# A change to a kernel

A Trainium2 kernel in Tile for eight cores. Each change is traced through the code before it is run; then its result is given, and at the end why.

## The inputs

From the reference program:

~~~python
kernel_name = 'mk_cond_resid_d2_seqx_r4_062244'
~~~

The reference program's inputs, by name, type and shape, before any split over the cores:

~~~text
x: bfloat16 [8, 512, 256]
cond_1024: bfloat16 [8, 256]
L0_cond_Wx: bfloat16 [256, 1024]
L0_cond_Wh: bfloat16 [256, 1024]
L0_cond_b: bfloat16 [1024]
L1_cond_w_W: bfloat16 [512, 512]
L1_cond_w_b: bfloat16 [512]
L1_cond_wx_W: bfloat16 [256, 256]
L1_cond_wx_b: bfloat16 [256]
L1_cond_wh_W: bfloat16 [256, 256]
L1_cond_wh_b: bfloat16 [256]
~~~

## The kernel

This version passes the check below.

~~~python
from contextlib import ExitStack
import numpy as np
from concourse import bass, mybir
from concourse.masks import make_identity
BF = mybir.dt.bfloat16
F32 = mybir.dt.float32
I32 = mybir.dt.int32
ACT = mybir.ActivationFunctionType
ALU = mybir.AluOpType
AX = mybir.AxisListType
ET = mybir.EngineType
T, D = 512, 256
L = 8
N = T // L
SWEEPS = 3
G0 = 3
TOL = 2.0 ** -8
GROUPS = [list(range(8))]
def input_shard_spec():
    return {
        "x": (("core_a", "core_b", "hbm"), None, None),
        "cond_1024": (("core_a", "core_b", "hbm"), None),
    }
def kernel(tc, ins, outs):
    nc = tc.nc
    out = outs[0]
    x, cond = ins["x"], ins["cond_1024"]
    with ExitStack() as es:
        pool = es.enter_context(tc.sbuf_pool(name="const", bufs=1))
        sb = es.enter_context(tc.sbuf_pool(name="work", bufs=3))
        ps = es.enter_context(tc.psum_pool(name="ps", bufs=1))
        xt = pool.tile([128, 4, D], BF, name="xt")
        wx0 = pool.tile([128, 2, 1024], BF, name="wx0")
        wh0 = pool.tile([128, 2, 1024], BF, name="wh0")
        w1 = pool.tile([128, 4, 512], BF, name="w1")
        wx1 = pool.tile([128, 2, 256], BF, name="wx1")
        wh1 = pool.tile([128, 2, 256], BF, name="wh1")
        rowsA = pool.tile([128, 128], BF, name="rowsA")
        rowsB = pool.tile([128, 128], BF, name="rowsB")
        ct = pool.tile([128, 2], BF, name="ct")
        idt = pool.tile([128, 128], BF, name="idt")
        warm = pool.tile([128, 1], F32, name="warm")
        zeros = pool.tile([128, 128], BF, name="zeros")
        nc.vector.memset(rowsA[:], 0.0)
        nc.vector.memset(zeros[:], 0.0)
        make_identity(nc, idt[:])
        nc.gpsimd.memset(rowsB[:], 0.0)
        row = lambda a: a.rearrange("(m p) -> m p", p=128)
        with tc.manual_schedule(engines={ET.SP, ET.Activation}):
            def columns(w, n, m, e):
                cols = slice(m * 128, e * 128)
                nc.sync.dma_start(out=w[:, :, cols], in_=ins[n].rearrange("(k p) m -> p k m", p=128)[:, :, cols])
            nc.scalar.activation(warm[:], zeros[:, 0:1], ACT.Sigmoid)
            xj = x[0].rearrange("(p j) d -> p j d", j=4)
            nc.sync.dma_start(out=xt[:, 0:2], in_=xj[:, 0:2])
            columns(wx0, "L0_cond_Wx", 6, 8)
            nc.sync.dma_start(out=rowsA[0:8, :], in_=row(ins["L0_cond_b"]))
            columns(wx0, "L0_cond_Wx", 0, 2)
            columns(wx0, "L0_cond_Wx", 4, 6)
            nc.sync.dma_start(out=xt[:, 2:4], in_=xj[:, 2:4])
            columns(wx0, "L0_cond_Wx", 2, 4)
            for m, e in ((6, 8), (0, 4), (4, 6)):
                columns(wh0, "L0_cond_Wh", m, e)
            nc.sync.dma_start(out=rowsB[0:4, :], in_=row(ins["L1_cond_w_b"]))
            nc.sync.dma_start(out=rowsB[4:6, :], in_=row(ins["L1_cond_wh_b"]))
            nc.sync.dma_start(out=rowsB[6:8, :], in_=row(ins["L1_cond_wx_b"]))
            nc.sync.dma_start(out=w1[:], in_=ins["L1_cond_w_W"].rearrange("(k p) m -> p k m", p=128))
            nc.sync.dma_start(out=wx1[:], in_=ins["L1_cond_wx_W"].rearrange("(k p) m -> p k m", p=128))
            nc.sync.dma_start(out=wh1[:], in_=ins["L1_cond_wh_W"].rearrange("(k p) m -> p k m", p=128))
        with nc.allow_non_contiguous_dma(reason="256 values"):
            nc.gpsimd.dma_start(out=ct[:], in_=cond[0].rearrange("(k p) -> p k", p=128))
        ones = pool.tile([128, 1], BF, name="ones")
        nc.gpsimd.memset(ones[:], 1.0)
        xT = pool.tile([128, 2, L, N], BF, name="xT")
        xW = pool.tile([128, L, 8, N], BF, name="xW")
        ind = pool.tile([128, 8, 128], BF, name="ind")
        HB, GH, CB = ([None] + [pool.tile([128, 2, N + 2], BF, name=f"{n}{p}") for p in range(1, SWEEPS + 1)]
                      for n in ("HB", "GH", "CB"))
        START, END = slice(1, N + 1), slice(2, N + 2)
        PIECES = [(0, 2), (2, 1), (3, 1), (4, 1), (5, 1), (6, 1), (7, 1)]
        Y = [pool.tile([n * N, D], BF, name=f"Y{s}") for s, n in PIECES]
        every = [pool.tile([n * N, 8, D], BF, name=f"every{s}") for s, n in PIECES]
        bA = pool.tile([128, 8], F32, name="bA")
        mx = pool.tile([1, 1], F32, name="mx")
        mxs = pool.tile([1, 8], F32, name="mxs")
        sl = lambda m: slice(m * 128, (m + 1) * 128)
        GATE = {"g": 6, "i": 0, "f": 2, "o": 4}
        def mm(dst, w, rhs):
            nc.tensor.matmul(dst, w, rhs, start=False, stop=True, skip_group_check=True)
        def inject(dst, src, w=None):
            nc.tensor.matmul(dst, idt[:] if w is None else w, src, start=True, stop=False, skip_group_check=True)
        with tc.manual_schedule(engines={ET.PE, ET.Activation, ET.DVE, ET.Pool}):
            nc.vector.tensor_copy(ind[:], idt[:, 0:8].unsqueeze(2).to_broadcast([128, 8, 128]))
            for p in range(1, SWEEPS + 1):
                nc.gpsimd.memset(CB[p][:, :, 1:2], 0.0)
            ys = [pool.tile([128, 2, 2, N], BF, name=f"y{s}") for s, n in PIECES[:-1]]
            lasts = {n: pool.tile([128, 2, 2, N], BF, name=f"last_{n}") for n in ("x2", "zh", "ut")}
            for y in [*ys[1:], *lasts.values()]:
                nc.gpsimd.memset(y[:, :, 1], 0.0)
            wt = ps.tile([128, 128], F32, name="wt", tag="o")
            for i in range(18):
                nc.tensor.matmul(wt[:], zeros[:], zeros[:], start=True, stop=True)
            tps, halves = {}, (slice(0, 2), slice(2, 4))
            def x_turn(i):
                if i == 1:
                    both = ps.tile([128, 2, 2, 128], BF, name="tp1", tag="t")
                for k in range(2):
                    tps[i, k] = both[:, k] if i == 1 else ps.tile([128, 2, 128], BF, name=f"tp0{k}", tag="gi"[k])[:]
                    for j in range(2):
                        nc.tensor.transpose(tps[i, k][:, j], xt[:, 2 * i + j, k * 128:(k + 1) * 128], idt[:])
            def x_copy(i, engines, ks=(0, 1), hss=(0, 1)):
                js = halves[i]
                for hs in hss:
                    for k in ks:
                        eng = nc.vector.tensor_copy if engines[k] == "v" else nc.scalar.copy
                        eng(xT[:, k, hs * 4 + js.start:hs * 4 + js.stop, :],
                            tps[i, k].rearrange("p j (c h) -> p h j c", h=2)[:, hs])
            x_turn(0)
            x_copy(0, "vs")
            blocks = {}
            def x_bias(key, quarter, ms, tag):
                if key not in blocks:
                    blocks[key] = ps.tile([128, 4, 2, N], F32, name="pt", tag=tag), quarter, ms[0]
                pt, _, m0 = blocks[key]
                inject(pt[:, ms[0] - m0:ms[-1] + 1 - m0], ind[:, ms[0]:ms[-1] + 1, :], rowsA[:])
            def x_part(key, quarter, ms, tag, bias=True):
                if bias:
                    x_bias(key, quarter, ms, tag)
                elif key not in blocks:
                    blocks[key] = ps.tile([128, 4, 2, N], F32, name="pt", tag=tag), quarter, ms[0]
                pt, _, m0 = blocks[key]
                st = slice(2 * quarter, 2 * quarter + 2)
                for m in ms:
                    for k in range(2):
                        nc.tensor.matmul(pt[:, m - m0], wx0[:, k, sl(m)], xT[:, k, st, :],
                                         start=(bias is False and k == 0), stop=(k == 1), skip_group_check=True)
            def evac(eng, key, e=slice(0, 2), ms=slice(0, 4)):
                pt, quarter, m0 = blocks[key]
                if isinstance(ms, int):
                    ms = slice(0, ms)
                n = ms.stop - ms.start
                dst = xW[:, 2 * quarter + e.start:2 * quarter + e.stop, m0 + ms.start:m0 + ms.stop, :].rearrange("p s m c -> p m s c")
                src = pt[:, ms, e, :]
                if eng == "b":
                    bias = bA[:, m0 + ms.start:m0 + ms.stop].unsqueeze(2).unsqueeze(3).to_broadcast([128, n, e.stop - e.start, N])
                    nc.vector.tensor_tensor(dst, src, bias, ALU.add)
                elif eng == "sb":
                    for m in range(n):
                        col = m0 + ms.start + m
                        nc.scalar.activation(dst[:, m], src[:, m], ACT.Identity, bias=bA[:, col:col + 1])
                else:
                    (nc.vector.tensor_copy if eng == "v" else nc.scalar.copy)(dst, src)
            E0, E1 = slice(0, 1), slice(1, 2)
            IF, OG = range(0, 4), range(4, 8)
            def beside(tick, place):
                match tick, place:
                    case 0, "c":
                        evac("v", "g", E1, 2)
                        x_copy(1, "vv", [0], [0])
                    case 0, "th":
                        evac("s", "o", E1, 2)
                        evac("s", "if", E1, slice(2, 4))
                    case 0, "h":
                        nc.vector.tensor_copy(bA[:], bt[:])
                        x_copy(1, "vv", [0], [1])
                        x_copy(1, "vv", [1])
                        evac("v", "g", E0, 2)
                    case 1, "so":
                        evac("s", "if", E0)
                    case 1, "pe":
                        x_part("og1", 1, OG, "t", bias=False)
                        x_part("if1", 1, IF, "QP")
                    case 1, "c":
                        evac("b", "og1", E0)
                    case 1, "th":
                        evac("s", "if1", E0, slice(0, 2))
                        evac("s", "if1", E0, slice(2, 4))
                    case 1, "h":
                        evac("v", "o", E0, 2)
                        evac("b", "og1", E1)
                    case 2, "so":
                        evac("s", "if1", E1)
                    case 2, "pe":
                        x_part("if2", 2, IF, "R", bias=False)
                        x_part("og2", 2, OG, "z", bias=False)
                    case 2, "h":
                        evac("b", "if2", E0)
                        evac("b", "og2", E0)
                    case 3, "pe":
                        x_part("og3", 3, OG, "QP", bias=False)
                        x_part("if3", 3, (0, 1), "t")
                    case 3, "c":
                        evac("b", "if2", E1)
                    case 3, "th":
                        evac("sb", "og3", ms=slice(0, 2))
                    case 3, "h":
                        evac("b", "og2", E1)
                        evac("b", "og3", ms=slice(2, 4))
                    case 4, "z":
                        x_part("if3", 3, (2, 3), "t")
                    case 5, "so":
                        evac("s", "if3", E0)
                    case 6, "so":
                        evac("s", "if3", E1)
                        for B in (*HB[1:], *GH[1:]):
                            nc.gpsimd.tensor_copy(B[:, :, 1:2], ct[:].unsqueeze(2))
            def inject_gate(n, s):
                bank = ps.tile([128, 2, N], F32, name=f"p{n}", tag=n)
                inject(bank[:], xW[:, s, GATE[n]:GATE[n] + 2, :])
                return bank
            def inject_r():
                R = ps.tile([128, 2, N], F32, name="R", tag="R")
                inject(R[:], ind[:, 0:2, 0:N], rowsB[:])
                return R
            tile = lambda name: sb.tile([128, 2, N], BF, name=name)
            steps = []
            st = (None, None, None)
            for p in range(SWEEPS):
                if p > 0:
                    st = tuple(B[p][:, :, START] for B in (HB, CB, GH))
                for s in range(L):
                    if s == L - 1:
                        new = tuple(B[p + 1][:, :, END] for B in (HB, CB, GH))
                    else:
                        new = tuple(tile(n)[:] for n in ("hn", "cn", "gn"))
                    if p == 0 and s < G0:
                        new = (new[0], new[1], None)
                    steps.append((s, st, new, p == SWEEPS - 1, p > 0 or s >= G0))
                    st = new
            gap = {i: (B, sb.tile([128, 2, N - 1], BF, name=f"dd{i}"), sb.tile([128, 2, N - 1], BF, name=f"d2{i}"))
                   for i, B in enumerate((HB, CB, GH))}
            def gap_diff(i):
                B, dd, _ = gap[i]
                nc.vector.tensor_tensor(dd[:], B[SWEEPS - 1][:, :, 2:N + 1], B[SWEEPS][:, :, 2:N + 1], ALU.subtract)
            def gap_square(i):
                _, dd, d2 = gap[i]
                nc.vector.tensor_tensor(d2[:], dd[:], dd[:], ALU.mult)
            HELD = len(PIECES) - 3
            def store(eng, q):
                s, n = PIECES[q]
                for e in range(n):
                    eng.dma_start(out=out.rearrange("r (c s) d -> s c r d", s=L)[s + e], in_=every[q][e * N:(e + 1) * N])
            def send(cc, q):
                inc = cc.remote_dma_broadcast_einops(every[q][:], Y[q][:], remote_sem=cc.sems[q], repeat="R p d -> S p R d")
                cc.wait_inc(cc.sems[q], inc, acquire=[every[q][:]])
                if q != HELD:
                    store(nc.sync, q)
            gt0 = {}
            x_bias("g", 0, (6, 7), "QP")
            x_bias("if", 0, (0, 1), "R")
            for key, n, ms, tag in (("g", "g", (6, 7), "QP"), ("if", "i", (0, 1), "R"), ("o", "o", (4, 5), "z")):
                x_part(key, 0, ms, tag, bias=True if n == "o" else None)
                gt0[n] = tile(f"s{n}")
                nc.scalar.activation(gt0[n][:], blocks[key][0][:, 0:2, 0, :], ACT.Tanh if n == "g" else ACT.Sigmoid)
                if n == "i":
                    evac("s", "if", E1, 2)
            x_turn(1)
            bt = ps.tile([128, 8], BF, name="bt", tag="o")
            nc.tensor.transpose(bt[:], rowsA[0:8, :], idt[:8, :8])
            x_part("if", 0, (2, 3), "R")
            nt = len(steps)
            with tc.collective(replica_groups=GROUPS, shared_outs=[e[:] for e in every] + [mxs[:]], sems=len(PIECES) + 1) as cc:
                banks = x2 = pend = R = None
                copies, parts = [], [None, None]
                def product(dst, w, rhs):
                    for m in range(2):
                        for k in range(2):
                            mm(dst[:, m], w(k, m), rhs[:, k])
                RX, RG = (lambda k, m: w1[:, k, sl(m)]), (lambda k, m: w1[:, 2 + k, sl(m)])
                ZX, ZG = (lambda k, m: w1[:, k, sl(2 + m)]), (lambda k, m: w1[:, 2 + k, sl(2 + m)])
                QG, PX = (lambda k, m: wh1[:, k, sl(m)]), (lambda k, m: wx1[:, k, sl(m)])
                def emit_y(s, between=lambda: None):
                    q = next(i for i, (a, n) in enumerate(PIECES) if a + n - 1 == s) if any(a + n - 1 == s for a, n in PIECES) else None
                    if q is None:
                        between()
                        return
                    n = PIECES[q][1]
                    tp = ps.tile([128, D], BF, name="tpo", tag="f" if s == L - 2 else "t")
                    for k in range(2):
                        if k == 1:
                            between()
                        nc.tensor.transpose(tp[:, k * 128:(k + 1) * 128], ys[q][:, k], idt[:])
                    def copy():
                        (nc.vector.tensor_copy if s == L - 2 else nc.scalar.copy)(Y[q][:], tp[0:n * N])
                        send(cc, q)
                    copies.append(copy)
                for tick in range(nt):
                    gru = tick > 0 and steps[tick - 1][4]
                    s, (h, c, _), (hn, cn, _), _, _ = steps[tick]
                    if h is None:
                        gt = gt0
                    else:
                        gt = {}
                        for n in "gifo":
                            if n not in banks:
                                banks[n] = inject_gate(n, s)
                            product(banks[n], lambda k, m: wh0[:, k, sl(GATE[n] + m)], h)
                        for n in "gifo":
                            gt[n] = tile(f"s{n}")
                            nc.scalar.activation(gt[n][:], banks[n][:], ACT.Tanh if n == "g" else ACT.Sigmoid)
                    while copies:
                        copies.pop()()
                    beside(tick, "so")
                    if pend is not None:
                        pend()
                        pend = None
                    beside(tick, "pe")
                    if c is None:
                        nc.vector.tensor_tensor(cn, gt["i"][:], gt["g"][:], ALU.mult)
                    else:
                        t1, t2 = tile("t1"), tile("t2")
                        nc.vector.tensor_tensor(t1[:], gt["i"][:], gt["g"][:], ALU.mult)
                        nc.vector.tensor_tensor(t2[:], gt["f"][:], c, ALU.mult)
                        nc.vector.tensor_tensor(cn, t1[:], t2[:], ALU.add)
                    beside(tick, "c")
                    if gru:
                        s1, (_, _, g), (_, _, gn), emit, _ = steps[tick - 1]
                        if R is None:
                            R = inject_r()
                        product(R, RX, x2)
                        QP = ps.tile([128, 4, N], F32, name="QP", tag="QP")
                        inject(QP[:], ind[:, 4:8, 0:N], rowsB[:])
                        product(QP[:, 2:4], PX, x2)
                        if g is not None:
                            product(R, RG, g)
                            product(QP, QG, g)
                        Z = ps.tile([128, 2, N], F32, name="Z", tag="z")
                        inject(Z[:], ind[:, 2:4, 0:N], rowsB[:])
                        product(Z, ZX, x2)
                        if g is not None:
                            product(Z, ZG, g)
                        beside(tick, "z")
                        rr = tile("rr")
                        nc.scalar.activation(rr[:], R[:], ACT.Sigmoid)
                        R = None
                    th = tile("th")
                    nc.scalar.activation(th[:], cn, ACT.Tanh)
                    beside(tick, "th")
                    if gru:
                        z = tile("z")
                        nc.scalar.activation(z[:], Z[:], ACT.Sigmoid)
                        rq = tile("rq")
                        nc.vector.tensor_tensor(rq[:], rr[:], QP[:, 0:2], ALU.mult)
                    def add_rq():
                        mm(QP[:, 2:4], idt[:], rq[:])
                    if gru and tick == G0 + 1:
                        add_rq()
                    if tick + 1 < nt:
                        banks = {n: inject_gate(n, steps[tick + 1][0]) for n in {0: "gi", 1: "g"}.get(tick, "gifo")}
                    if gru:
                        R = inject_r()
                    if tick > 1 and steps[tick - 2][3]:
                        if tick == nt - 1:
                            add_rq()
                            emit_y(steps[tick - 2][0])
                        else:
                            emit_y(steps[tick - 2][0], add_rq)
                    elif gru and tick != G0 + 1:
                        add_rq()
                    nc.vector.tensor_tensor(hn, gt["o"][:], th[:], ALU.mult)
                    if steps[tick][4]:
                        x2n = tile("x2") if tick + 1 < nt else lasts["x2"][:, :, 0]
                        nc.vector.tensor_tensor(x2n[:, :], xT[:, :, s, :], hn, ALU.add)
                    beside(tick, "h")
                    if gru:
                        tm = tile("tm")
                        nc.scalar.activation(tm[:], QP[:, 2:4], ACT.Tanh)
                        u = tile("u")
                        nc.vector.tensor_scalar(u[:], z[:], -1.0, 1.0, ALU.mult, ALU.add)
                        zh = None
                        if g is not None:
                            zh = tile("zh")
                            nc.vector.tensor_tensor(zh[:], z[:], g, ALU.mult)
                        def pend(u=u, tm=tm, zh=zh, gn=gn, x2=x2, s1=s1, emit=emit):
                            if zh is None:
                                nc.vector.tensor_tensor(gn, u[:], tm[:], ALU.mult)
                                return
                            ut = tile("ut")
                            nc.vector.tensor_tensor(ut[:], u[:], tm[:], ALU.mult)
                            parts[:] = zh, ut
                            nc.vector.tensor_tensor(gn, zh[:], ut[:], ALU.add)
                            if emit:
                                q = [i for i, (a, n) in enumerate(PIECES) if a <= s1][-1]
                                first, n = PIECES[q]
                                (nc.vector if s1 == L - 2 else nc.gpsimd).tensor_tensor(ys[q][:, :, s1 - first], x2[:, :], gn, ALU.add)
                    if steps[tick][4]:
                        x2 = x2n
                while copies:
                    copies.pop()()
                pend()
                _, (_, _, g), (_, _, gn), _, _ = steps[-1]
                product(R, RX, x2)
                P, Q, Z = (ps.tile([128, 2, N], F32, name=n, tag=t) for n, t in (("P", "o"), ("Q", "QP"), ("Z", "z")))
                inject(P[:], ind[:, 6:8, 0:N], rowsB[:])
                product(R, RG, parts[0])
                inject(Q[:], ind[:, 4:6, 0:N], rowsB[:])
                product(R, RG, parts[1])
                rr, z, rq, tm, u = (tile(n) for n in ("rr", "z", "rq", "tm", "u"))
                nc.scalar.activation(rr[:], R[:], ACT.Sigmoid)
                product(P, PX, x2)
                product(Q, QG, g)
                inject(Z[:], ind[:, 2:4, 0:N], rowsB[:])
                product(Z, ZX, x2)
                product(Z, ZG, g)
                nc.scalar.activation(z[:], Z[:], ACT.Sigmoid)
                gap_diff(0)
                gap_diff(1)
                nc.vector.tensor_tensor(rq[:], rr[:], Q[:], ALU.mult)
                emit_y(L - 2)
                yt = [ps.tile([128, 128], F32, name=f"yt{k}", tag="gi"[k]) for k in range(2)]
                for k in range(2):
                    nc.tensor.matmul(yt[k][:], lasts["x2"][:, k], idt[:], start=True, stop=False, skip_group_check=True)
                mm(P[:], idt[:], rq[:])
                nc.scalar.activation(tm[:], P[:], ACT.Tanh)
                gap_square(0)
                copies.pop()()
                nc.vector.tensor_scalar(u[:], z[:], -1.0, 1.0, ALU.mult, ALU.add)
                zh, ut = (lasts[n][:, :, 0] for n in ("zh", "ut"))
                nc.vector.tensor_tensor(zh, z[:], g, ALU.mult)
                for k in range(2):
                    mm(yt[k][:], lasts["zh"][:, k], idt[:])
                nc.vector.tensor_tensor(ut, u[:], tm[:], ALU.mult)
                for k in range(2):
                    mm(yt[k][:], lasts["ut"][:, k], idt[:])
                nc.vector.tensor_tensor(gn, zh, ut, ALU.add)
                nc.scalar.copy(Y[-1][:, 0:128], yt[0][0:N])
                store(nc.scalar, HELD)
                nc.vector.tensor_copy(Y[-1][:, 128:], yt[1][0:N])
                send(cc, len(PIECES) - 1)
                gap_diff(2)
                gap_square(1)
                gap_square(2)
                sums = ps.tile([1, 3, N - 1], F32, name="sums", tag="t")
                for i in range(3):
                    for k in range(2):
                        nc.tensor.matmul(sums[:, i], ones[:], gap[i][2][:, k], start=(k == 0), stop=(k == 1), skip_group_check=True)
                nc.vector.tensor_reduce(mx[:], sums[:], AX.XY, ALU.max)
                inc = cc.remote_dma_broadcast_einops(mxs[:], mx[:], remote_sem=cc.sems[-1], repeat="R p f -> S p (R f)")
                cc.wait_inc(cc.sems[-1], inc, acquire=[mxs[:]])
            top = pool.tile([1, 1], F32, name="top")
            nc.vector.tensor_reduce(top[:], mxs[:], AX.X, ALU.max)
            v = nc.values_load(top[0:1, 0:1].bitcast(I32), min_val=0, max_val=2 ** 31 - 1)
            with tc.If(v > int(np.float32(D * TOL ** 2).view(np.int32)), preferred_fallthrough_block=False):
                xo = pool.tile([128, 2, T], BF, name="xo")
                wo = pool.tile([128, 8, T], BF, name="wo")
                yo = pool.tile([128, 2, T], BF, name="yo")
                nc.vector.tensor_copy(xo[:].rearrange("p k (c s) -> p k s c", s=L), xT[:])
                for m in range(8):
                    nc.vector.tensor_copy(wo[:, m].rearrange("p (c s) -> p s c", s=L), xW[:, :, m])
                one = lambda name, n=2: pool.tile([128, n, 1], BF, name=name)
                h, c, g = one("h1"), one("c1"), one("g1")
                nc.vector.tensor_copy(h[:], HB[1][:, :, 1:2])
                nc.vector.tensor_copy(g[:], HB[1][:, :, 1:2])
                nc.vector.memset(c[:], 0.0)
                xi, wi, gs, gg, t1, t2, th, x2, fu, rq, tm, dl, yi = (
                    one(f"o{i}", n) for i, n in enumerate((2, 8, 6, 2, 2, 2, 2, 2, 4, 2, 2, 2, 2)))
                with tc.For_i(0, T, 1) as i:
                    nc.vector.tensor_copy(xi[:], xo[:, :, bass.ds(i, 1)])
                    nc.vector.tensor_copy(wi[:], wo[:, :, bass.ds(i, 1)])
                    A = ps.tile([128, 8, 1], F32, name="A", tag="i")
                    inject(A[:], wi[:])
                    for m in range(8):
                        for k in range(2):
                            mm(A[:, m], wh0[:, k, sl(m)], h[:, k])
                    nc.scalar.activation(gs[:], A[:, 0:6], ACT.Sigmoid)
                    nc.scalar.activation(gg[:], A[:, 6:8], ACT.Tanh)
                    nc.vector.tensor_tensor(t1[:], gs[:, 0:2], gg[:], ALU.mult)
                    nc.vector.tensor_tensor(t2[:], gs[:, 2:4], c[:], ALU.mult)
                    nc.vector.tensor_tensor(c[:], t1[:], t2[:], ALU.add)
                    nc.scalar.activation(th[:], c[:], ACT.Tanh)
                    nc.vector.tensor_tensor(h[:], gs[:, 4:6], th[:], ALU.mult)
                    nc.vector.tensor_tensor(x2[:], xi[:], h[:], ALU.add)
                    G = ps.tile([128, 8, 1], F32, name="G", tag="R")
                    inject(G[:], ind[:, :, 0:1], rowsB[:])
                    for m in range(2):
                        for k in range(2):
                            mm(G[:, 4 + m], wh1[:, k, sl(m)], g[:, k])
                            mm(G[:, 6 + m], wx1[:, k, sl(m)], x2[:, k])
                            for j in (m, 2 + m):
                                mm(G[:, j], w1[:, k, sl(j)], x2[:, k])
                                mm(G[:, j], w1[:, 2 + k, sl(j)], g[:, k])
                    nc.scalar.activation(fu[:], G[:, 0:4], ACT.Sigmoid)
                    nc.vector.tensor_tensor(rq[:], fu[:, 0:2], G[:, 4:6], ALU.mult)
                    mm(G[:, 6:8], idt[:], rq[:])
                    nc.scalar.activation(tm[:], G[:, 6:8], ACT.Tanh)
                    nc.vector.tensor_tensor(dl[:], g[:], tm[:], ALU.subtract)
                    nc.vector.tensor_tensor(dl[:], dl[:], fu[:, 2:4], ALU.mult)
                    nc.vector.tensor_tensor(g[:], tm[:], dl[:], ALU.add)
                    nc.vector.tensor_tensor(yi[:], x2[:], g[:], ALU.add)
                    nc.vector.tensor_copy(yo[:, :, bass.ds(i, 1)], yi[:])
                again = [pool.tile([128, 8, D], BF, name=f"again{j}") for j in range(4)]
                for j in range(4):
                    tp = ps.tile([128, D], BF, name="tp2", tag="t")
                    for k in range(2):
                        nc.tensor.transpose(tp[:, k * 128:(k + 1) * 128], yo[:, k, j * 128:(j + 1) * 128], idt[:])
                    nc.scalar.copy(xt[:, j], tp[:])
                with tc.collective(replica_groups=GROUPS, shared_outs=[a[:] for a in again], sems=4) as cc:
                    for j in range(4):
                        inc = cc.remote_dma_broadcast_einops(again[j][:], xt[:, j], remote_sem=cc.sems[j], repeat="R p d -> S p R d")
                        cc.wait_inc(cc.sems[j], inc, acquire=[again[j][:]])
                        nc.sync.dma_start(out=out.rearrange("r (j p) d -> j p r d", j=4)[j], in_=again[j][:])
~~~

## The check

Each version is built for the chip and then run in the instruction-level simulator with its race detector on. The run must end, and the outputs must be finite and agree with the reference within bounds. A version can fail by a data race, a semaphore race, a deadlock, NaN or inf, wrong values, a read of memory that it has not written, or a refusal by the build. The simulator fills memory that was never written with NaN and refuses most reads of bytes that still belong to an earlier tile. Tile gives a tile its slot at its first write; tiles of one tag take their slots in the order in which the code first writes them, while other ready work may be reordered; a deadlock over slots is found when the kernel is built. The race detector takes semaphore waits and drains, with what follows from them, as order. Queue order serves between TensorE's matmuls and transposes, except in the row-tile case below; on another engine it does not order a compute instruction's write after an earlier compute instruction's read, whatever the distance. It also counts as data races, when nothing orders them, two engines on one PSUM bank and 32-partition quadrant, reads included; two matmuls from different row tiles of one tiling mode into one bank and quadrant; and two Pool instructions in which different Q7 cores both read or both write the same 16 partitions, the cores being counted from each operand's start partition. A wait on an engine's compute instruction covers its earlier compute instructions. Most reads of SBUF or PSUM bytes last written under another tensor's name are refused, padding included.

## Change 1, to the kernel above

~~~diff
--- before.py
+++ after.py
@@ -57,10 +57,12 @@
             nc.sync.dma_start(out=rowsA[0:8, :], in_=row(ins["L0_cond_b"]))
             columns(wx0, "L0_cond_Wx", 0, 2)
             columns(wx0, "L0_cond_Wx", 4, 6)
+            columns(wh0, "L0_cond_Wh", 6, 8)
+            columns(wx0, "L0_cond_Wx", 2, 4)
+            columns(wh0, "L0_cond_Wh", 0, 2)
+            columns(wh0, "L0_cond_Wh", 2, 4)
             nc.sync.dma_start(out=xt[:, 2:4], in_=xj[:, 2:4])
-            columns(wx0, "L0_cond_Wx", 2, 4)
-            for m, e in ((6, 8), (0, 4), (4, 6)):
-                columns(wh0, "L0_cond_Wh", m, e)
+            columns(wh0, "L0_cond_Wh", 4, 6)
             nc.sync.dma_start(out=rowsB[0:4, :], in_=row(ins["L1_cond_w_b"]))
             nc.sync.dma_start(out=rowsB[4:6, :], in_=row(ins["L1_cond_wh_b"]))
             nc.sync.dma_start(out=rowsB[6:8, :], in_=row(ins["L1_cond_wx_b"]))
@@ -105,7 +107,7 @@
                 if i == 1:
                     both = ps.tile([128, 2, 2, 128], BF, name="tp1", tag="t")
                 for k in range(2):
-                    tps[i, k] = both[:, k] if i == 1 else ps.tile([128, 2, 128], BF, name=f"tp0{k}", tag="gi"[k])[:]
+                    tps[i, k] = both[:, k] if i == 1 else ps.tile([128, 2, 128], BF, name=f"tp0{k}", tag="ft"[k])[:]
                     for j in range(2):
                         nc.tensor.transpose(tps[i, k][:, j], xt[:, 2 * i + j, k * 128:(k + 1) * 128], idt[:])
             def x_copy(i, engines, ks=(0, 1), hss=(0, 1)):
@@ -118,90 +120,97 @@
             x_turn(0)
             x_copy(0, "vs")
             blocks = {}
-            def x_bias(key, quarter, ms, tag):
-                if key not in blocks:
-                    blocks[key] = ps.tile([128, 4, 2, N], F32, name="pt", tag=tag), quarter, ms[0]
-                pt, _, m0 = blocks[key]
-                inject(pt[:, ms[0] - m0:ms[-1] + 1 - m0], ind[:, ms[0]:ms[-1] + 1, :], rowsA[:])
-            def x_part(key, quarter, ms, tag, bias=True):
+            def x_block(key, steps, ms, tag):
+                blocks[key] = ps.tile([128, len(ms), len(steps), N], F32, name="pt", tag=tag), steps, ms[0]
+            def x_bias(key, ms):
+                pt, steps, m0 = blocks[key]
+                inject(pt[:, ms[0] - m0:ms[-1] + 1 - m0], ind[:, ms[0]:ms[-1] + 1, 0:len(steps) * N], rowsA[:])
+            def x_part(key, ms, bias=True):
                 if bias:
-                    x_bias(key, quarter, ms, tag)
-                elif key not in blocks:
-                    blocks[key] = ps.tile([128, 4, 2, N], F32, name="pt", tag=tag), quarter, ms[0]
-                pt, _, m0 = blocks[key]
-                st = slice(2 * quarter, 2 * quarter + 2)
-                for m in ms:
-                    for k in range(2):
-                        nc.tensor.matmul(pt[:, m - m0], wx0[:, k, sl(m)], xT[:, k, st, :],
-                                         start=(bias is False and k == 0), stop=(k == 1), skip_group_check=True)
-            def evac(eng, key, e=slice(0, 2), ms=slice(0, 4)):
-                pt, quarter, m0 = blocks[key]
-                if isinstance(ms, int):
-                    ms = slice(0, ms)
-                n = ms.stop - ms.start
-                dst = xW[:, 2 * quarter + e.start:2 * quarter + e.stop, m0 + ms.start:m0 + ms.stop, :].rearrange("p s m c -> p m s c")
-                src = pt[:, ms, e, :]
+                    x_bias(key, ms)
+                pt, steps, m0 = blocks[key]
+                for k in range(2):
+                    for m in ms:
+                        nc.tensor.matmul(pt[:, m - m0], wx0[:, k, sl(m)], xT[:, k, steps[0]:steps[-1] + 1, :],
+                                         start=(bias is False and k == 0 and m == ms[0]), stop=(k == 1), skip_group_check=True)
+            def evac(eng, key, ms=None, es=None):
+                pt, steps, m0 = blocks[key]
+                ms, es = ms or range(m0, m0 + pt.shape[1]), es or range(len(steps))
+                m, e = slice(ms[0], ms[-1] + 1), slice(es[0], es[-1] + 1)
+                dst = xW[:, steps[0] + e.start:steps[0] + e.stop, m, :].rearrange("p s m c -> p m s c")
+                src = pt[:, ms[0] - m0:ms[-1] + 1 - m0, e, :]
                 if eng == "b":
-                    bias = bA[:, m0 + ms.start:m0 + ms.stop].unsqueeze(2).unsqueeze(3).to_broadcast([128, n, e.stop - e.start, N])
+                    bias = bA[:, m].unsqueeze(2).unsqueeze(3).to_broadcast([128, len(ms), len(es), N])
                     nc.vector.tensor_tensor(dst, src, bias, ALU.add)
-                elif eng == "sb":
-                    for m in range(n):
-                        col = m0 + ms.start + m
-                        nc.scalar.activation(dst[:, m], src[:, m], ACT.Identity, bias=bA[:, col:col + 1])
                 else:
                     (nc.vector.tensor_copy if eng == "v" else nc.scalar.copy)(dst, src)
-            E0, E1 = slice(0, 1), slice(1, 2)
+            COLS = {n: range(m, m + 2) for n, m in GATE.items()}
             IF, OG = range(0, 4), range(4, 8)
+            E0, E1 = range(0, 1), range(1, 2)
+            def direct(s, gates, bias=True):
+                for n in gates:
+                    if (n, s) not in blocks:
+                        x_block((n, s), [s], COLS[n], n)
+                    x_part((n, s), COLS[n], bias)
             def beside(tick, place):
                 match tick, place:
                     case 0, "c":
-                        evac("v", "g", E1, 2)
-                        x_copy(1, "vv", [0], [0])
+                        evac("v", ("g", 1))
                     case 0, "th":
-                        evac("s", "o", E1, 2)
-                        evac("s", "if", E1, slice(2, 4))
+                        evac("s", ("i", 1))
+                        evac("s", ("o", 1))
                     case 0, "h":
-                        nc.vector.tensor_copy(bA[:], bt[:])
-                        x_copy(1, "vv", [0], [1])
-                        x_copy(1, "vv", [1])
-                        evac("v", "g", E0, 2)
-                    case 1, "so":
-                        evac("s", "if", E0)
-                    case 1, "pe":
-                        x_part("og1", 1, OG, "t", bias=False)
-                        x_part("if1", 1, IF, "QP")
+                        evac("v", "o0")
+                        evac("v", ("f", 1))
+                        evac("v", "g0")
+                    case 1, "o":
+                        x_part("if0", COLS["f"])
+                        x_block("og2", [4, 5], OG, "z")
+                        x_part("og2", COLS["o"], False)
+                        x_turn(1)
+                        x_part("og2", COLS["g"], False)
+                    case 1, "sf":
+                        evac("s", "if0")
+                        x_copy(1, "vs", [1], [0])
                     case 1, "c":
-                        evac("b", "og1", E0)
+                        x_copy(1, "vs", [0])
+                        x_block("if2", [4, 5], IF, "QP")
+                        x_part("if2", IF, False)
+                        direct(2, "gifo")
                     case 1, "th":
-                        evac("s", "if1", E0, slice(0, 2))
-                        evac("s", "if1", E0, slice(2, 4))
+                        evac("s", ("g", 2))
+                        evac("s", ("i", 2))
                     case 1, "h":
-                        evac("v", "o", E0, 2)
-                        evac("b", "og1", E1)
+                        evac("v", ("f", 2))
+                        evac("v", ("o", 2))
+                        x_copy(1, "vv", [1], [1])
+                        evac("b", "og2", es=E0)
+                    case 2, "pe":
+                        direct(3, "gifo")
+                        x_block("og3", [6, 7], OG, "R")
+                        x_part("og3", OG)
                     case 2, "so":
-                        evac("s", "if1", E1)
-                    case 2, "pe":
-                        x_part("if2", 2, IF, "R", bias=False)
-                        x_part("og2", 2, OG, "z", bias=False)
+                        evac("s", ("g", 3))
+                        evac("s", ("i", 3))
+                    case 2, "c":
+                        evac("v", ("f", 3))
+                        evac("v", ("o", 3))
                     case 2, "h":
-                        evac("b", "if2", E0)
-                        evac("b", "og2", E0)
+                        evac("b", "og2", es=E1)
+                        evac("b", "if2", es=E0)
                     case 3, "pe":
-                        x_part("og3", 3, OG, "QP", bias=False)
-                        x_part("if3", 3, (0, 1), "t")
+                        x_block("if3", [6, 7], IF, "t")
+                        x_part("if3", IF, False)
+                    case 3, "so":
+                        evac("s", "og3", es=E0)
                     case 3, "c":
-                        evac("b", "if2", E1)
+                        evac("b", "if2", es=E1)
                     case 3, "th":
-                        evac("sb", "og3", ms=slice(0, 2))
+                        evac("s", "og3", es=E1)
                     case 3, "h":
-                        evac("b", "og2", E1)
-                        evac("b", "og3", ms=slice(2, 4))
-                    case 4, "z":
-                        x_part("if3", 3, (2, 3), "t")
-                    case 5, "so":
-                        evac("s", "if3", E0)
+                        evac("b", "if3", es=E0)
+                        evac("b", "if3", es=E1)
                     case 6, "so":
-                        evac("s", "if3", E1)
                         for B in (*HB[1:], *GH[1:]):
                             nc.gpsimd.tensor_copy(B[:, :, 1:2], ct[:].unsqueeze(2))
             def inject_gate(n, s):
@@ -246,18 +255,25 @@
                 if q != HELD:
                     store(nc.sync, q)
             gt0 = {}
-            x_bias("g", 0, (6, 7), "QP")
-            x_bias("if", 0, (0, 1), "R")
-            for key, n, ms, tag in (("g", "g", (6, 7), "QP"), ("if", "i", (0, 1), "R"), ("o", "o", (4, 5), "z")):
-                x_part(key, 0, ms, tag, bias=True if n == "o" else None)
+            x_block("g0", [0], COLS["g"], "QP")
+            x_block("if0", [0], IF, "R")
+            x_block("o0", [0], COLS["o"], "z")
+            first = (("g", "g0"), ("i", "if0"), ("o", "o0"))
+            for n, key in first:
+                x_bias(key, COLS[n])
+            bt = ps.tile([128, 8], BF, name="bt", tag="o")
+            nc.tensor.transpose(bt[:], rowsA[0:8, :], idt[:8, :8])
+            nc.vector.tensor_copy(bA[:], bt[:])
+            for n, key in first:
+                if n == "o":
+                    for a in "gi":
+                        x_block((a, 1), [1], COLS[a], a)
+                        x_bias((a, 1), COLS[a])
+                x_part(key, COLS[n], None)
                 gt0[n] = tile(f"s{n}")
                 nc.scalar.activation(gt0[n][:], blocks[key][0][:, 0:2, 0, :], ACT.Tanh if n == "g" else ACT.Sigmoid)
-                if n == "i":
-                    evac("s", "if", E1, 2)
-            x_turn(1)
-            bt = ps.tile([128, 8], BF, name="bt", tag="o")
-            nc.tensor.transpose(bt[:], rowsA[0:8, :], idt[:8, :8])
-            x_part("if", 0, (2, 3), "R")
+            direct(1, "gi", None)
+            direct(1, "of")
             nt = len(steps)
             with tc.collective(replica_groups=GROUPS, shared_outs=[e[:] for e in every] + [mxs[:]], sems=len(PIECES) + 1) as cc:
                 banks = x2 = pend = R = None
@@ -292,19 +308,21 @@
                     else:
                         gt = {}
                         for n in "gifo":
-                            if n not in banks:
-                                banks[n] = inject_gate(n, s)
+                            if n == "o":
+                                beside(tick, "o")
                             product(banks[n], lambda k, m: wh0[:, k, sl(GATE[n] + m)], h)
                         for n in "gifo":
                             gt[n] = tile(f"s{n}")
                             nc.scalar.activation(gt[n][:], banks[n][:], ACT.Tanh if n == "g" else ACT.Sigmoid)
+                            if n == "f":
+                                beside(tick, "sf")
                     while copies:
                         copies.pop()()
+                    beside(tick, "pe")
                     beside(tick, "so")
                     if pend is not None:
                         pend()
                         pend = None
-                    beside(tick, "pe")
                     if c is None:
                         nc.vector.tensor_tensor(cn, gt["i"][:], gt["g"][:], ALU.mult)
                     else:
@@ -346,7 +364,7 @@
                     if gru and tick == G0 + 1:
                         add_rq()
                     if tick + 1 < nt:
-                        banks = {n: inject_gate(n, steps[tick + 1][0]) for n in {0: "gi", 1: "g"}.get(tick, "gifo")}
+                        banks = {n: blocks[n, tick + 1][0][:, :, 0, :] if tick < 3 else inject_gate(n, steps[tick + 1][0]) for n in "gifo"}
                     if gru:
                         R = inject_r()
                     if tick > 1 and steps[tick - 2][3]:
~~~

### Trace

1. Inventory, in diff order.
 - DMA: `wh0` columns are loaded in pairs, interleaved with `wx0`; `xt[:, 2:4]` moves later.
 - `x_turn(0)`: tags become "f" and "t" instead of "g" and "i".
 - Helpers: `x_block` is new; `x_part` runs k outside m and starts only once; `evac` takes ranges and drops "sb".
 - `direct` builds per-step gate blocks in tags g, i, f, o.
 - `beside`: new places "o" and "sf"; all of ticks 0-3 are rewritten.
 - Setup: g0, if0, o0 go in QP, R, z; `bt` and the `bA` copy move before the first gates.
 - Tick loop: "pe" moves before "so" and `pend`; `banks` for ticks 1-3 come from `blocks`.

2. DMA coverage. `wh0` gets 6-8, 0-2, 2-4, 4-6: all eight. `wx0` gets 6-8, 0-2, 4-6, 2-4: all eight. The four `xt` rows are still loaded. Readers are traced later and wait on these writes.

3. Which steps of `xT` exist when? `x_copy(i)` writes `hs * 4 + js.start:hs * 4 + js.stop`, so half 0 fills steps 0, 1, 4, 5 and half 1 fills 2, 3, 6, 7.
 - Setup blocks need steps 0 and 1; og2 and if2 need 4 and 5. These follow from `x_copy(0, "vs")`.
 - `direct(2, ...)` at tick 1 "c" needs step 2. k=1, hs=0 is copied in "sf", and k=0, both halves, just before in "c".
 - `direct(3, ...)`, og3 and if3 come at ticks 2 and 3, after `x_copy(1, "vv", [1], [1])` at tick 1 "h". Nothing reads an unwritten step.

4. Accumulation bits. `start=(bias is False and k == 0 and m == ms[0])` leaves m=5 of og2 with no start of its own. Does it add to stale data? The Trainium skill's PSUM page says a first_mm matmul clears the bits of the whole 2 KiB bank over the quadrants it writes, and a later matmul overwrites where the bit is clear. All blocks use 128 partitions, so m=4, k=0 clears z and m=5, k=0 overwrites; k=1 adds.
 - The second og2 call starts at m=6 and clears bits for columns 4 and 5, which have already received both k. Their data stays. m=7 overwrites, then adds.
 - if0: the i columns get an inject with start, then two adds. At tick 1 the f inject starts again; the i columns are finished and only read afterwards. Correct.
 - `x_part(..., None)`: `None is False` is false, so no start; the preceding `x_bias` set the bits for every written column.

5. Bias. Blocks with False (og2, if2, if3) are evacuated with "b", which adds `bA`. Blocks with injected bias (g0, if0, o0, steps 1-3, og3) use "v" or "s". No block gets the bias twice or not at all. `bA` is filled in setup from `bt`, whose transpose follows the DMA of `rowsA`.

6. `xW` coverage, eight steps by eight column groups.
 - Step 0: o0 and g0 at tick 0 "h", if0 at tick 1 "sf".
 - Step 1: g, i, o, f in tick 0. Step 2: g, i, f, o in tick 1. Step 3: four in tick 2.
 - Steps 4, 5: og2 at tick 1 "h" and tick 2 "h"; if2 at tick 2 "h" and tick 3 "c".
 - Steps 6, 7: og3 at tick 3 "so" and "th"; if3 at tick 3 "h".
 `inject_gate(n, 4)` comes late in tick 3 and needs step 4 only, whose four gates are written by tick 2 "h". Step 5 is needed in tick 4, step 6 in tick 5. Each evacuation of a step-1 to step-3 block is traced before the `product` that adds the h term, so the copy holds the x part alone.

7. Slots, one bank per tag, eight tags. Is any tile first written before its predecessor's last reader can run?
 - f: tp00 -> (f,1) -> (f,2) -> (f,3) -> pf. tp00 is read by `x_copy(0)`; (f,1) by tick 0 "h" and the tick 1 sigmoid, before `direct(2)` in "c"; (f,2) by tick 1 "h" and the tick 2 sigmoid, before `direct(3)` in "pe".
 - o: wt -> bt -> (o,1). `nc.vector.tensor_copy(bA[:], bt[:])` precedes. g and i behave as f.
 - t: tp01 -> tp1 -> if3. tp1's last reader is tick 1 "h"; if3 starts at tick 3 "pe" and is drained in tick 3 "h".
 - QP: g0 -> if2 -> QP at tick 4. if2's last reader is tick 3 "c".
 - R: if0 -> og3 -> R at tick 4. if0 is read in "sf" of tick 1; og3 starts at tick 2 "pe" and ends at tick 3 "th".
 - z: o0 -> og2 -> Z at tick 4. o0 is read at tick 0 "h"; og2 ends at tick 2 "h".
 The largest blocks are 4 x 2 x 64 x 4 = 2048 bytes, exactly one bank.

8. Engine-order cycle in tick 1? PE runs products g, i, f, the f half of if0, og2, the transposes, og2 again, then product o. ACT runs sigmoids/tanh of g, i, f, then `evac("s", "if0")`, the k=1 copy, then o. ACT waits only on earlier PE work. DVE makes `cn` after t1 and t2, then copies k=0; PE's `direct(2)` waits for that, and ACT's tanh waits for `cn`, with no edge back from PE. The evacuations (g,2), (i,2) follow their matmuls. No cycle.

9. `banks` at ticks 0, 1, 2 index `blocks[n, tick + 1]`: keys for 1 exist from setup, 2 from tick 1 "c", 3 from tick 2 "pe". At tick 3 and later `inject_gate` is used. `[:, :, 0, :]` gives [128, 2, 64], which `dst[:, m]` and the activation accept. The removed `if n not in banks` had served partial dictionaries; now all four are filled. Tick 0 has h None and uses `gt0`.

10. Operands and conflicts. PSUM readers are ACT and DVE only; Pool work is unchanged. Matmul widths are at most 512 (og3's inject, 4 x 128). Transposes stay BF16 into BF16. `pend` is None through tick 4, so moving "pe" alters no GRU order. Same-bank pairs, such as the DVE evacuation of (g,1) and the PE product into it, are accesses of one tile, which the scheduler orders by bank.

11. Names: `steps` is a parameter or local inside the helpers and does not disturb the outer list; `first` inside `pend` is local. `COLS`, `IF`, `OG` precede every call that uses them.

12. Weighing. The riskiest new access is the unstarted first matmul of m=5, 7 and the like, closed by the single start on `ms[0]` clearing the whole bank. Slot order and coverage of `xW` close as well. Keeping steps 1-3 in fp32 instead of through a bf16 `xW` only removes rounding. A pass is expected.

Verdict before the run: it passes the check (chance of passing: 87 in 100).

### Result

The version passed the check.

## Why change 1 passed

A near version read memory that it had not written, or went out of bounds:

~~~text
concourse.bass_interp.WorkerFailure: Worker process crashed during simulation: 1 (exit code 1), 2 (exit code 1), 3 (exit code 1), 4 (exit code 1), 5 (exit code 1), 6 (exit code 1), 7 (exit code 1), 8 (exit code 1)
Worker 1 raised RuntimeError: Attempt to read data for sbuf tensor xT_146 (id: 19) accessed memory that's uninitialized
(The other workers' errors are in this exception's `raised`, and on stderr.)
~~~

From that version to this one:

~~~diff
--- before.py
+++ after.py
@@ -173,10 +173,9 @@
                         evac("s", "if0")
                         x_copy(1, "vs", [1], [0])
-                    case 1, "pe":
+                    case 1, "c":
+                        x_copy(1, "vs", [0])
                         x_block("if2", [4, 5], IF, "QP")
                         x_part("if2", IF, False)
                         direct(2, "gifo")
-                    case 1, "c":
-                        x_copy(1, "vs", [0])
                     case 1, "th":
                         evac("s", ("g", 2))
~~~

The riskiest place is tick 1, where the x part of step 2 is formed in the same tick that fills `xT` for steps 2 and 3. `x_copy(1, "vs", [1], [0])` at "sf" writes only k=1 of those steps. `x_copy(1, "vs", [0])` at "c" writes k=0 for steps 2, 3, 6 and 7. In this version that line comes first in case `1, "c"`, and `direct(2, "gifo")` follows it, so each matmul on `xT[:, k, steps[0]:steps[-1] + 1, :]` with step 2 has a writer earlier in the trace. Tile derives the wait from that program order.

The near version kept `x_block("if2", ...)`, `x_part("if2", ...)` and `direct(2, "gifo")` in case `1, "pe"`, which the loop calls before "c". The if2 block reads steps 4 and 5, filled by `x_copy(0, "vs")`. `direct(2, ...)` then reads k=0 of step 2 with no write yet traced, so no dependency holds the matmul back. The message names `xT_146` as uninitialized, which fits; the reading matmul is not named and is likely the first of `direct(2, "gifo")`. The deciding rule comes from the message and the check: memory must be written before it is read. Moving the three lines behind the copy is the whole difference.

On a chip. No chip run of this version is shown, and a pass in the simulator leaves that open.

The trace in hindsight. Step 3 decided it: it lists which steps each half of `x_copy` fills and closes `direct(2, ...)` with "k=0, both halves, just before in "c"", the very order the near version lacked. The counts hold: largest block 4 x 2 x 64 x 4 = 2048 bytes, `xW` complete over eight steps, QP, R and z reused by the GRU from tick 4. Step 12 named the unstarted matmuls as the riskiest access; the near run puts the risk at the `xT` reads, already closed in step 3. The pass settles, in the check, the bits, slot order and engine order of steps 4, 7 and 8.

To carry over. When work is moved between hook points of one loop tick, list for each moved read every slice it takes (here k and step of `xT`) and check that the copy filling that slice is called earlier in program order.
